# Transformer block with causal attention, context cross-attention and routed mixture of experts

A Trainium2 kernel in raw Bass, and a series of changes to it. Each change is traced through the code, then its result is given.

For each of four batches the kernel runs causal attention in 16 steps of four heads, and beside them it walks numbered places of the previous batch's context cross-attention and routing. The last batch's cross-attention runs beside the first blocks of a shared expert, followed by the remaining shared blocks, the eight routed experts and a second shared pass over the tokens. The tensor engine multiplies and transposes into eight PSUM banks, the scalar engine makes exponentials, SiLU and high parts, the vector engine makes low parts, reductions and sums, and the sync engine loads tokens and weights by DMA. Weight buffers reuse the SBUF bytes of the closed attention buffers, and each weight is split into a high and a low F32R part. Every order between engines is made by counting semaphores with absolute targets such as `j * BA + BA`.

## The inputs

The reference program's inputs, by name, type and shape:

~~~text
x: float32 [4, 512, 512]
ctx_1024: float32 [4, 512, 256]
L0_attn_w_atten: float32 [1536, 512]
L0_attn_w_proj: float32 [512, 512]
L0_xattn_Wq: float32 [128, 256]
L0_xattn_bq: float32 [128]
L0_xattn_Wk: float32 [128, 256]
L0_xattn_bk: float32 [128]
L0_ffn_W_router: float32 [512, 8]
L0_ffn_We_gate: float32 [8, 512, 352]
L0_ffn_We_up: float32 [8, 512, 352]
L0_ffn_We_down: float32 [8, 352, 512]
L0_ffn_Ws_gate: float32 [512, 704]
L0_ffn_Ws_up: float32 [512, 704]
L0_ffn_Ws_down: float32 [704, 512]
~~~

## The kernel

This version passes the check below. Parts that the changes do not touch are left out, as marked.

~~~python
from contextlib import ExitStack
import numpy as np
import concourse.bass as bass
from concourse import mybir
P = 128
F32 = mybir.dt.float32
F32R = mybir.dt.float32r
I32 = mybir.dt.int32
ALU = mybir.AluOpType
ACT = mybir.ActivationFunctionType
AX_X = mybir.AxisListType.X
BATCHES, TOKENS, DIM = 4, 512, 512
CTX = 256
HEADS, HDIM = 16, 32
EXPERTS, EDIM = 8, 352
SHARED = 2
SLOTS = EXPERTS + SHARED
TT = TOKENS // P
TILES = BATCHES * TT
CC = DIM // P
GROUPS = HEADS * HDIM // P
GH = P // HDIM
STEPS = GROUPS * TT
BT = 256
BA = BT // P
BLOCKS = BATCHES * TOKENS // BT
ROUTED_BLOCKS = 2 * BLOCKS + EXPERTS - 1
SLOT_COLS = (ROUTED_BLOCKS + 1) * BA
GU_SIZE, D_SIZE = SLOTS * 2 * DIM * EDIM, SLOTS * EDIM * DIM
EXP_LAG, DIVIDE_LAG, TURN_LAG, WEIGH_LAG = 1, 2, 3, 4
HCHUNKS = [(f * P, min(P, EDIM - f * P)) for f in range((EDIM + P - 1) // P)]
NF = len(HCHUNKS)
EPS = 1e-5
SCALE = float(HDIM) ** -0.5
MASKED = -1e30
LOWEST = -3e38
def build(nc, x, ctxT, waT, wpT, wqT, wkT, bq, bk, wr, we, cosT, sinT, out):
    with ExitStack() as stack:
        def sb(name, shape, dt=F32):
            return stack.enter_context(nc.sbuf_tensor(name, shape, dt))
        def sem(name):
            return stack.enter_context(nc.semaphore(name))
# ... lines 43 to 48 left out
        xn3_d = nc.dram_tensor("xn3_d", [BATCHES * TOKENS, DIM], F32).ap()
        token_d = nc.dram_tensor("token_d", [SLOT_COLS * P, 1], I32).ap()
        y_d = nc.dram_tensor("y_d", [(ROUTED_BLOCKS + 1) * BT, DIM], F32).ap()
        attention = stack.enter_context(ExitStack())
        def sb(name, shape, dt=F32):
            return attention.enter_context(nc.sbuf_tensor(name, shape, dt))
        wa_sb = sb("wa_sb", [P, CC, 3 * DIM])
        cos_sb = sb("cos_sb", [P, TOKENS])
        sin_sb = sb("sin_sb", [P, TOKENS])
        xnT = sb("xnT", [P, CC, TOKENS])
        rope_a = [sb(f"rope_a{i}", [P, TOKENS]) for i in range(2)]
        rope_b = [sb(f"rope_b{i}", [P, TOKENS]) for i in range(2)]
        room = 3 * (2 * CC * EDIM + NF * DIM) - (CC * 3 * DIM + 2 * TOKENS + CC * TOKENS + 4 * TOKENS)
        sb("spare", [P, room])
        mask = sb("mask", [P, TOKENS])
        v_sb = sb("v_sb", [P, TT, DIM])
        qs = sb("qs", [3 * HDIM, 2, GH, TOKENS], F32R)
        ks = sb("ks", [3 * HDIM, 2, GH, TOKENS], F32R)
        assert WEIGH_LAG == TT
        probs = [sb(f"probs{i}", [P, GH, (i + 1) * P]) for i in range(TT)]
        probsT = [sb(f"probsT{i}", [P, GH, (TT - 1 + i) * P]) for i in range(2)]
        mx = sb("mx", [P, 2, GH])
        nb = sb("nb", [P, 2, GH])
        sums = sb("sums", [P, 2, GH])
        rsum = sb("rsum", [P, 2, GH])
        ctx_sb = sb("ctx_sb", [P, CTX // P, TOKENS])
        wp_sb = sb("wp_sb", [P, CC, DIM])
        wq_sb = sb("wq_sb", [P, CTX // P, P])
# ... lines 77 to 96 left out
        r_sc = sb("r_sc", [P, TT, EXPERTS])
        r_t = sb("r_t", [P, TT, EXPERTS])
        r_m = sb("r_m", [P, TT])
        r_oh = sb("r_oh", [P, TT, EXPERTS])
        attention.close()
        def sb(name, shape, dt=F32):
            return stack.enter_context(nc.sbuf_tensor(name, shape, dt))
        gu_raw = sb("gu_raw", [P, 2 * CC, EDIM])
        d_raw = sb("d_raw", [P, NF, DIM])
        gu_hi, d_hi, gu_lo, d_lo = [], [], [], []
        for k in range(2):
            gu_hi.append(sb(f"gu_hi{k}", [P, 2 * CC, EDIM], F32R))
            d_hi.append(sb(f"d_hi{k}", [P, NF, DIM], F32R))
            gu_lo.append(sb(f"gu_lo{k}", [P, 2 * CC, EDIM], F32R))
            d_lo.append(sb(f"d_lo{k}", [P, NF, DIM], F32R))
        sg = sb("sg", [P, NF, BT])
        hf = sb("hf", [P, NF, BT])
        h_hi = sb("h_hi", [P, NF, BT], F32R)
        h_lo = sb("h_lo", [P, NF, BT], F32R)
        y_sb = sb("y_sb", [P, BA, DIM])
        class Path:
            def __init__(self, name):
                self.x = sb(name + "_x", [P, BA, DIM])
                self.xT_hi = sb(name + "_xT_hi", [P, CC, BT], F32R)
# ... lines 121 to 157 left out
        ps = stack.enter_context(nc.psum_tensor("ps", [P, 8, 512], F32))
        S_BANK, T_BANK, O_BANK, QK_BANK, X_BANK = 0, 2, 4, 5, 6
        XT_BANK, Y_BANK, COUNT_BANK = 3, 5, 7
        CTX_QK = 0
        LN2_TURNS = {2: (0, 1), 4: (2, 3)}
        ENERGIES = {6: (0, 1), 12: (2, 3)}
        E_MAX, E_EXP, E_DIVIDE, E_TURN, E_COPY = 1, 2, 3, 4, 5
        MIXES = {18: (0,), 19: (1,), 20: (2,), 21: (3,)}
        LN3_TURNS = {24: (0, 1), 26: (2, 3)}
        ROUTE = 28
        CROSS_PLACES = ROUTE + 2
        NEXT_NORM = 27
        NEXT_TURNS = {31: (0, 1), 33: (2, 3)}
        NEXT_QK = {35: 0, 37: 1}
        SPLIT_PLACES = (28, 30, 32, 34, 36, 38)
        EARLY_BLOCKS, EARLY_PERIOD = 4, 7
        EARLY_GU = {1: 0, 2: 1, 3: 2}
        EARLY_TURN = 4
        EARLY_Y = {7: 0, 8: 1}
        EARLY_PLACES = (EARLY_BLOCKS - 1) * EARLY_PERIOD + 10
        QK_PLACES = {0: 0, 2: 1}
        def early(place, steps):
            for j in range(EARLY_BLOCKS):
                if place - j * EARLY_PERIOD in steps:
                    yield j, steps[place - j * EARLY_PERIOD]
        def later(steps, by):
            return {place + by: value for place, value in steps.items()}
        def places(step, head):
            return (2 * step + head // 2,) if head % 2 == 1 else ()
        def later_group(place):
# ... lines 188 to 259 left out
        def pass_wait(eng):
            eng.nop().then_inc(waited, 1)
        W_LOADS = 7
        STACK = 2 * 3 * GH * 16
        ROUTER_LINKS = 19
        def weight_chunks(gu, d):
            return ([gu[:, i:i + 2, :] for i in range(0, 2 * CC, 2)] +
                    [d[:, 0:NF - 1, :], d[0:HCHUNKS[-1][1], NF - 1, :]])
        WC = CC + 2
        RAW = 3 * 16
        def block_range(eng, e):
            lo = eng.value_load(first_i[0:1, bass.ds(e, 1)], min_val=0, max_val=ROUTED_BLOCKS - 1)
            hi = eng.value_load(first_i[0:1, bass.ds(e + 1, 1)], min_val=1, max_val=ROUTED_BLOCKS)
            return lo, hi
# ... lines 274 to 277 left out
        NCTX = CTX // P
        block = stack.enter_context(nc.Block())
        @block.sync
        def _(sp):
# ... lines 282 to 285 left out
            def stack_heads(b, g):
                for i, (stacks, parts) in enumerate(((qs, (rope_b, rope_b, rope_a)), (ks, (rope_b, rope_a, rope_b)))):
                    sp.wait_ge(rope_done, b * (2 * GROUPS) + (2 * g + i + 1))
                    for j, part in enumerate(parts):
                        for h in range(GH):
                            sp.dma_start(stacks[j * HDIM:(j + 1) * HDIM, g % 2, h, :].bitcast(F32),
                                         part[i][h * HDIM:(h + 1) * HDIM, :]).then_inc(stacked, 16)
            def store_xn3(p, ln):
                sp.wait_ge(ln_xn, ln * TT + TT)
# ... lines 295 to 303 left out
            for loaded, moves in loads:
                if loaded is w_loaded:
                    stack_heads(0, 0)
                for dst, src in moves:
                    sp.dma_start(dst, src).then_inc(loaded, 16)
            gu_v = we[0:GU_SIZE].rearrange("(r p n) -> p r n", p=P, n=EDIM)
            d_v = we[GU_SIZE:GU_SIZE + D_SIZE].rearrange("(r n) -> r n", n=DIM)
            def load_weights(s):
                if not isinstance(s, int) or s:
                    sp.wait_ge(lo_made, s * WC)
                f0, fn = HCHUNKS[-1]
                sp.dma_start(gu_raw[:], gu_v[:, bass.ds(s * (2 * CC), 2 * CC), :]).then_inc(raw_loaded, 16)
                sp.dma_start(d_raw[:, 0:NF - 1, :], d_v[bass.ds(s * EDIM, (NF - 1) * P), :]
                             .rearrange("(f p) n -> p f n", p=P)).then_inc(raw_loaded, 16)
                sp.dma_start(d_raw[0:fn, NF - 1, :], d_v[bass.ds(s * EDIM + f0, fn), :]).then_inc(raw_loaded, 16)
            def beside(b, p, last=False):
                if p is not None:
# ... lines 321 to 332 left out
            beside(BATCHES - 1, BATCHES - 2, last=True)
            def load_tokens(block):
                sp.dma_start(shared.x[:], xn3_v[:, bass.ds(block * BA, BA), :]).then_inc(shared.x_loaded, 16)
            load_context(BATCHES - 1)
            sp.wait_ge(yT_done, BATCHES * GROUPS)
            load_tokens(0)
            load_weights(1)
            for j in range(EARLY_BLOCKS):
                sp.wait_ge(shared.x_turned, j * BA + BA)
                load_tokens(j + 1)
            store_xn3(BATCHES - 1, BATCHES * 3 - 1)
            sp.wait_ge(consts_b, 6)
            sp.dma_start(token_d.rearrange("(p n) o -> p (n o)", p=P), table_zero[:]).then_inc(table_cleared, 16)
            sp.wait_ge(xn3_stored, 16 * BATCHES + 1)
            for j in range(EARLY_BLOCKS, EARLY_BLOCKS + 2):
                sp.wait_ge(shared.x_turned, j * BA + BA)
                load_tokens(j + 1)
            load_weights(2)
            with sp.Fori(EARLY_BLOCKS + 2, BLOCKS) as j:
                sp.wait_ge(shared.x_turned, j * BA + BA)
                load_tokens((j + 1) % BLOCKS)
            sp.wait_ge(slots_ready, 1)
            def store_blocks(e):
                lo, hi = block_range(sp, e)
                with sp.Fori(lo, hi) as j:
                    sp.wait_ge(routed.y_out, j * BA + (BA + 2))
                    sp.dma_start(y_d[bass.ds(j * BT, BT), :].rearrange("(a p) d -> p a d", p=P), y_sb[:])\
                        .then_inc(y_stored, 16)
            with sp.Fori(0, EXPERTS - 1) as e:
                load_weights(e + 3)
                store_blocks(e)
            store_blocks(EXPERTS - 1)
            total = sp.value_load(first_i[0:1, EXPERTS:EXPERTS + 1], min_val=1, max_val=ROUTED_BLOCKS)
            with sp.Fori(total, ROUTED_BLOCKS + 1) as j:
                sp.dma_start(y_d[bass.ds(j * BT, BT), :].rearrange("(a p) d -> p a d", p=P),
                             zero_row[:].unsqueeze(1).to_broadcast([P, BA, DIM])).then_inc(y_stored, 16)
            with sp.Fori(0, BLOCKS) as j:
                sp.wait_ge(shared.x_turned, j * BA + (BLOCKS + 1) * BA)
                load_tokens((j + 1) % BLOCKS)
                sp.wait_ge(tile_done, j + 1)
                sp.dma_start(out_v[:, bass.ds(j * BA, BA), :], acc[:, bass.ds(j * BA, BA), :]).then_inc(stored, 16)
            sp.wait_ge(stored, 16 * BLOCKS)
        @block.gpsimd
        def _(pool):
            nc.gpsimd.memset(ident[:], 0.0).then_inc(zeroed, 1)
            nc.gpsimd.memset(mask[:], 0.0).then_inc(zeroed, 1)
            nc.gpsimd.memset(power[:], -0.5).then_inc(zeroed, 1)
            pool.wait_ge(zeroed, 3)
            nc.gpsimd.affine_select(out=ident[:], in_=ident[:], compare_op=ALU.not_equal, fill=1.0, base=0,
                                    pattern=[[-1, P]], channel_multiplier=1).then_inc(consts, 1)
            diag = mask[:, TOKENS - P:TOKENS]
            nc.gpsimd.affine_select(out=diag, in_=diag, compare_op=ALU.is_ge, fill=MASKED, base=0,
                                    pattern=[[-1, P]], channel_multiplier=1).then_inc(consts, 1)
            nc.gpsimd.iota(iota8[:], pattern=[[0, TT], [1, EXPERTS]], base=0, channel_multiplier=0,
                           allow_small_or_imprecise_dtypes=True).then_inc(consts, 1)
            def root(ln):
                pool.wait_ge(ln_var, ln + 1)
# ... lines 390 to 400 left out
            pool.wait_ge(xn3_stored, 16 * BATCHES + 1)
            nc.gpsimd.memset(table_zero[:], 0).then_inc(consts_b, 1)
            nc.gpsimd.memset(tri[:], 1.0).then_inc(zeroed, 1)
            nc.gpsimd.memset(ones[:], 1.0).then_inc(consts_b, 1)
            nc.gpsimd.memset(zero_row[:], 0.0).then_inc(consts_b, 1)
            nc.gpsimd.iota(tok_i[:], pattern=[[P, TILES]], base=0, channel_multiplier=1).then_inc(consts_b, 1)
            nc.gpsimd.iota(steps[:], pattern=[[0, EXPERTS], [BT, BLOCKS - 1]], base=BT, channel_multiplier=0,
                           allow_small_or_imprecise_dtypes=True).then_inc(consts_b, 1)
            pool.wait_ge(zeroed, 4)
            nc.gpsimd.affine_select(out=tri[:], in_=tri[:], compare_op=ALU.is_ge, fill=0.0, base=-1,
                                    pattern=[[1, P]], channel_multiplier=-1).then_inc(consts_b, 1)
            pool.wait_ge(slots_ready, 1)
            pool.wait_ge(table_cleared, 16)
# ... lines 414 to 430 left out
            with pool.Fori(0, EXPERTS // 2) as pair:
                for k in range(2):
                    e = pair * 2 + k
                    lo, hi = block_range(pool, e)
                    with pool.Fori(lo, hi) as j:
                        pool.wait_ge(routed.x_turned, j * BA + BA)
                        pass_wait(pool)
                        gather(j + 1)
# ... lines 439 to 452 left out
        def _(act):
            def copy_turned(dst, ln, tiles):
                for t in tiles:
                    act.wait_ge(ln_tr, ln * TT + t + 1)
                    nc.scalar.copy(dst[:, :, t * P:(t + 1) * P],
                                   ps[:, X_BANK + t % 2, :].rearrange("p (c n) -> p c n", c=CC)).then_inc(ln_xnT, 1)
            def exponentials(b, n, h):
                w = (n % TT + 1) * P
                if h == 0:
                    act.wait_ge(nb_done, b * STEPS + n + 1)
                pr = probs[n % TT][:, h, 0:w]
                nc.scalar.activation(pr, pr, ACT.Exp, bias=nb[:, n % 2, h:h + 1], scale=SCALE,
                                     accum_out=sums[:, n % 2, h:h + 1]).then_inc(exp_done, 1)
            def copy_probsT(b, n, h):
                w = (n % TT + 1) * P
                if n >= 2 and h == 0:
                    act.wait_ge(pv_mm, b * STEPS + n - 1)
                act.wait_ge(pT_mm, b * HEADS * TT + GH * n + h + 1)
                nc.scalar.copy(probsT[n % 2][:, h, 0:w], ps[:, T_BANK + h % 2, 0:w]).then_inc(pT_done, 1)
            def copy_yT(b, n):
                if n % TT == TT - 1:
                    act.wait_ge(pv_mm, b * STEPS + n + 1)
                    nc.scalar.copy(yT[:, n // TT, :], ps[:, O_BANK, :]).then_inc(yT_done, 1)
            def cross(p, ln, place):
                if place == CTX_QK + 1:
                    for i, dst in enumerate((q2, k2)):
                        act.wait_ge(qk2_mm, p * 2 + i + 1)
                        nc.scalar.activation(dst[:], ps[:, X_BANK + i, :], ACT.Identity, bias=bias_sb[:, i:i + 1],
                                             scale=1.0).then_inc(qk2_done, 1)
                copy_turned(xn_xT, ln, LN2_TURNS.get(place - 1, ()))
                for t in ENERGIES.get(place - E_EXP, ()):
                    act.wait_ge(e_nb, p * TT + t + 1)
                    nc.scalar.activation(att[:, t % 2, :], ps[:, X_BANK + t % 2, :], ACT.Exp, bias=a_nb[:, t:t + 1],
                                         scale=1.0, accum_out=a_sums[:, t:t + 1]).then_inc(e_exp, 1)
                for t in ENERGIES.get(place - E_COPY, ()):
                    act.wait_ge(aT_mm, p * TT + t + 1)
                    nc.scalar.copy(attT[:, :, t * P:(t + 1) * P],
                                   ps[:, X_BANK + t % 2, :].rearrange("p (c n) -> p c n", c=TT)).then_inc(aT_done, 1)
                copy_turned(xn_xT, ln + 1, LN3_TURNS.get(place - 1, ()))
                if place == ROUTE + 1:
                    act.wait_ge(r_shift, p + 1)
                    nc.scalar.activation(r_sc[:], r_t[:], ACT.Exp).then_inc(r_exp, 1)
            def high_part(n, buf, i):
                src, dst = weight_chunks(gu_raw, d_raw)[i], weight_chunks(gu_hi[buf], d_hi[buf])[i]
                nc.scalar.copy(dst, src).then_inc(hi_made, 1)
            def attend(b, p, last=False):
                for t in range(TT):
                    act.wait_ge(v_mm, b * TT + t + 1)
                    nc.scalar.copy(v_sb[:, t, :], ps[:, X_BANK + t % 2, :]).then_inc(v_done, 1)
                for r in range(STEPS + WEIGH_LAG):
                    for h in range(GH):
                        if 0 <= r - EXP_LAG < STEPS:
                            exponentials(b, r - EXP_LAG, h)
                        if 0 <= r - TURN_LAG < STEPS:
                            copy_probsT(b, r - TURN_LAG, h)
                        for place in places(r, h):
                            if p is not None:
                                cross(p, b * 3 - 1, place)
                            if place - 1 in NEXT_TURNS and not last:
                                act.wait_ge(qk_mm, b * (2 * GROUPS) + 2 * GROUPS)
                                copy_turned(xnT, b * 3 + 1, NEXT_TURNS[place - 1])
                            if place in SPLIT_PLACES and last:
                                if place == SPLIT_PLACES[0]:
                                    act.wait_ge(raw_loaded, RAW)
                                    act.wait_ge(stacked, BATCHES * GROUPS * STACK)
                                high_part(0, 0, SPLIT_PLACES.index(place))
                    if 0 <= r - WEIGH_LAG < STEPS:
                        copy_yT(b, r - WEIGH_LAG)
            copy_turned(xnT, 0, range(TT))
            attend(0, None)
            act.wait_ge(w_loaded, 16 * W_LOADS)
            with act.Fori(1, BATCHES - 1) as b:
                attend(b, b - 1)
            attend(BATCHES - 1, BATCHES - 2, last=True)
            def split(n, buf):
                act.wait_ge(slot_done, n - 1)
                act.wait_ge(raw_loaded, n * RAW + RAW)
                for i in range(WC):
                    high_part(n, buf, i)
            def turn(path, block):
                for a in range(BA):
                    act.wait_ge(path.x_turned, block * BA + a + 1)
                    nc.scalar.copy(path.xT_hi[:, :, a * P:(a + 1) * P],
                                   ps[:, XT_BANK + a, :].rearrange("p (c n) -> p c n", c=CC)).then_inc(path.xT_hi_done, 1)
            def silu_chunk(path, j, f):
                fn = HCHUNKS[f][1]
                act.wait_ge(path.gu_mm, j * NF + f + 1)
                nc.scalar.activation(sg[0:fn, f, :], ps[0:fn, f, 0:BT], ACT.Silu).then_inc(path.sg_done, 1)
            def hidden_high(path, j, f):
                fn = HCHUNKS[f][1]
                act.wait_ge(path.h_done, j * NF + NF + f + 1)
                nc.scalar.copy(h_hi[0:fn, f, :], hf[0:fn, f, :]).then_inc(path.h_hi_done, 1)
            def silu(path, j):
                for f in range(NF + 1):
                    if f < NF:
                        silu_chunk(path, j, f)
                    if f >= 1:
                        hidden_high(path, j, f - 1)
                turn(path, j + 1)
            turn(shared, 0)
            for place in range(EARLY_PLACES):
                cross(BATCHES - 1, 3 * BATCHES - 2, place)
                for j, f in early(place, later(EARLY_GU, 1)):
                    silu_chunk(shared, j, f)
                for j, f in early(place, later(EARLY_GU, 2)):
                    hidden_high(shared, j, f)
                for j, _ in early(place, {EARLY_TURN + 1: 0}):
                    turn(shared, j + 1)
            for j in range(EARLY_BLOCKS, EARLY_BLOCKS + 2):
                silu(shared, j)
            act.wait_ge(raw_loaded, 2 * RAW)
            for i in range(WC):
                high_part(1, 1, i)
            with act.Fori(EARLY_BLOCKS + 2, BLOCKS) as j:
                silu(shared, j)
            turn(routed, 0)
            act.wait_ge(slots_ready, 1)
            with act.Fori(0, EXPERTS // 2) as pair:
                for k in range(2):
                    split(pair * 2 + (k + 2), k)
                    lo, hi = block_range(act, pair * 2 + k)
                    with act.Fori(lo, hi) as j:
                        silu(routed, j)
# ... lines 576 to 578 left out
        def _(pe):
# ... lines 580 to 591 left out
            def project_qk(b, g, i):
                e = 2 * g + i
                if not isinstance(b, int) or b or e:
                    pe.wait_ge(qk_used, b * (2 * GROUPS) + e)
                for c in range(CC):
                    col = i * DIM + g * P
# ... lines 598 to 600 left out
            def scores(b, n, h):
                g, i = divmod(n, TT)
                w = max((i + 1) * P, 2 * P)
                if h == 0:
                    pe.wait_ge(stacked, b * (GROUPS * STACK) + (g + 1) * STACK)
                if n or h >= 2:
                    pe.wait_ge(s_masked, b * HEADS * TT + GH * n + h - 1)
                nc.tensor.matmul(ps[:, S_BANK + h % 2, 0:w], qs[:, g % 2, h, i * P:(i + 1) * P],
                                 ks[:, g % 2, h, 0:w],
                                 start=True, stop=True).then_inc(s_mm, 1)
            def turn_probs(b, n, h):
                pe.wait_ge(p_ready, b * HEADS * TT + GH * n + h + 1)
# ... lines 613 to 618 left out
            def weigh(b, n, j):
                g, i = divmod(n, TT)
                if j == 0:
                    pe.wait_ge(pT_done, b * HEADS * TT + GH * n + GH)
                    if i == 0 and g >= 1:
                        pe.wait_ge(yT_done, b * GROUPS + g)
                for h in range(GH):
                    last = nc.tensor.matmul(ps[h * HDIM:(h + 1) * HDIM, O_BANK, i * P:(i + 1) * P],
# ... lines 627 to 631 left out
            def project_out(p, free):
                pe.wait_ge(yT_done, p * GROUPS + GROUPS)
                for semaphore, value in free:
                    pe.wait_ge(semaphore, value)
# ... lines 636 to 642 left out
            def cross(p, ln, place, free=None):
                if place == CTX_QK:
                    pe.wait_ge(ctx_loaded, p * 16 + 16)
                    pe.wait_ge(free[0], free[1])
                    for i, w in enumerate((wq_sb, wk_sb)):
                        for c in range(NCTX):
                            last = nc.tensor.matmul(ps[:, X_BANK + i, :], w[:, c, :], ctx_sb[:, c, :],
                                                    start=(c == 0), stop=(c == NCTX - 1))
                        last.then_inc(qk2_mm, 1)
                turn_ln(ln, LN2_TURNS.get(place, ()), [(qk2_done, p * 2 + 1), (qk2_done, p * 2 + 2)])
                for t in ENERGIES.get(place, ()):
                    if t < 2:
                        pe.wait_ge(ln_xnT, ln * TT + TT)
                    else:
                        pe.wait_ge(aT_done, p * TT + t - 1)
                    nc.tensor.matmul(ps[:, X_BANK + t % 2, :], q2[:, t * P:(t + 1) * P], k2[:], start=True, stop=True)\
                        .then_inc(e_mm, 1)
                for t in ENERGIES.get(place - E_TURN, ()):
                    pe.wait_ge(a_ready, p * TT + t + 1)
                    for c in range(TT):
                        last = nc.tensor.transpose(ps[:, X_BANK + t % 2, c * P:(c + 1) * P],
                                                   att[:, t % 2, c * P:(c + 1) * P], ident[:])
                    last.then_inc(aT_mm, 1)
                for t in MIXES.get(place, ()):
                    if t < 2:
                        pe.wait_ge(aT_done, p * TT + TT)
                    else:
                        pe.wait_ge(xm_added, p * TT + t - 1)
                    for c in range(TT):
                        last = nc.tensor.matmul(ps[:, X_BANK + t % 2, :], xn_xT[:, c, t * P:(t + 1) * P], attT[:, c, :],
                                                start=(c == 0), stop=(c == TT - 1))
                    last.then_inc(xm_mm, 1)
                turn_ln(ln + 1, LN3_TURNS.get(place, ()), [(xm_added, p * TT + TT - 1), (xm_added, p * TT + TT)])
                if place == ROUTE:
                    pe.wait_ge(ln_xnT, (ln + 1) * TT + TT)
                    for t in range(TT):
                        for c in range(CC):
                            last = nc.tensor.matmul(ps[:, X_BANK, t * EXPERTS:(t + 1) * EXPERTS],
                                                    xn_xT[:, c, t * P:(t + 1) * P], wr_sb[:, c, :],
                                                    start=(c == 0), stop=(c == CC - 1))
                    last.then_inc(r_mm, 1)
# ... lines 684 to 731 left out
            project_out(BATCHES - 1, [(r_shift, BATCHES - 1), (ln_xnT, (3 * BATCHES - 3) * TT + TT)])
            def turn(path, block):
                pe.wait_ge(path.x_loaded, block * (16 * path.loads) + 16 * path.loads)
                for a in range(BA):
                    for c in range(CC):
                        last = nc.tensor.transpose(ps[:, XT_BANK + a, c * P:(c + 1) * P], path.x[:, a, c * P:(c + 1) * P],
                                                   ident[:])
                    last.then_inc(path.x_turned, 1)
            def gate_up(path, j, buf, f):
                f0, fn = HCHUNKS[f]
                pe.wait_ge(path.h_done, j * NF + f + 1)
                for m in range(2):
                    terms = [(w, xT, m * CC + c, c) for w, xT in ((gu_hi[buf], path.xT_hi), (gu_lo[buf], path.xT_hi),
                                                                  (gu_hi[buf], path.xT_lo)) for c in range(CC)]
                    for i, (w, xT, r, c) in enumerate(terms):
                        last = nc.tensor.matmul(ps[0:fn, f, m * BT:(m + 1) * BT], w[:, r, f0:f0 + fn], xT[:, c, :],
                                                start=(i == 0), stop=(i == len(terms) - 1))
                last.then_inc(path.gu_mm, 1)
            def down(buf, f, a, bank):
                fn = HCHUNKS[f][1]
                for i, (h, w) in enumerate(((h_hi, d_hi[buf]), (h_hi, d_lo[buf]), (h_lo, d_hi[buf]))):
                    last = nc.tensor.matmul(ps[:, bank, :], h[0:fn, f, a * P:(a + 1) * P], w[0:fn, f, :],
                                            start=(f == 0 and i == 0), stop=(f == NF - 1 and i == 2),
                                            skip_group_check=True)
                return last
            def expert(path, j, buf):
                pe.wait_ge(path.xT_done, j * BA + BA)
                for f in range(NF):
                    gate_up(path, j, buf, f)
                turn(path, j + 1)
                pe.wait_ge(path.y_out, j * BA + BA)
                for f in range(NF):
                    pe.wait_ge(path.hT_done, j * NF + f + 1)
                    for a in range(BA):
                        last = down(buf, f, a, Y_BANK + a)
                        if f == NF - 1:
                            last.then_inc(path.y_mm, 1)
            turn(shared, 0)
            for place in range(EARLY_PLACES):
                cross(BATCHES - 1, 3 * BATCHES - 2, place, (proj_added, BATCHES * TT))
                for j, f in early(place, EARLY_GU):
                    if f == 0:
                        pe.wait_ge(lo_made, WC)
                        pe.wait_ge(shared.xT_done, j * BA + BA)
                    gate_up(shared, j, 0, f)
                for j, _ in early(place, {EARLY_TURN: 0}):
                    turn(shared, j + 1)
                for j, a in early(place, EARLY_Y):
                    pe.wait_ge(shared.hT_done, j * NF + NF)
                    pe.wait_ge(shared.y_out, j * BA + (BA + a))
                    for f in range(NF):
                        last = down(0, f, a, Y_BANK)
                    last.then_inc(shared.y_mm, 1)
            pe.wait_ge(r_shift, BATCHES)
            pe.wait_ge(consts_b, 6)
            pe.wait_ge(both_done, 1)
            flat = both[:].rearrange("p t e -> p (t e)")
            nc.tensor.matmul(ps[:, COUNT_BANK, 0:P], tri[:], flat, start=True, stop=True)
            nc.tensor.matmul(ps[:, COUNT_BANK, P:2 * P], ones[:], flat, start=True, stop=True).then_inc(count_mm, 1)
            with pe.Fori(EARLY_BLOCKS, BLOCKS) as j:
                expert(shared, j, 0)
            pe.wait_ge(shared.xT_done, (BLOCKS + 1) * BA)
            turn(routed, 0)
            pe.wait_ge(shared.y_out, (BLOCKS + 1) * BA)
            pe.wait_ge(slots_ready, 1)
            with pe.Fori(0, EXPERTS // 2) as pair:
                for k in range(2):
                    pe.wait_ge(lo_made, pair * (2 * WC) + WC * (k + 2))
# ... lines 800 to 811 left out
        def _(dve):
# ... lines 813 to 837 left out
            ROPE_LINKS = 5
            def rope(b, g, i):
                e = 2 * g + i
                if not isinstance(b, int) or b or g:
                    dve.wait_ge(stacked, b * (GROUPS * STACK) + g * STACK)
                links = b * (2 * GROUPS * ROPE_LINKS) + e * ROPE_LINKS
                raw, low, high = ps[:, QK_BANK, :], rope_a[i], rope_b[i]
                dve.wait_ge(qk_mm, b * (2 * GROUPS) + e + 1)
                pass_wait(dve)
                nc.vector.stream_shuffle(low[:], raw, swap).then_inc(rope_link, 1)
# ... lines 848 to 916 left out
            def cross(p, ln, place):
                for t in ENERGIES.get(place - E_MAX, ()):
                    dve.wait_ge(e_mm, p * TT + t + 1)
                    nc.vector.tensor_reduce(a_mx[:, t:t + 1], ps[:, X_BANK + t % 2, :], AX_X, ALU.max)\
                        .then_inc(e_max, 1)
                    dve.wait_ge(e_max, p * TT + t + 1)
                    nc.vector.tensor_scalar(a_nb[:, t:t + 1], a_mx[:, t:t + 1], -1.0, None, ALU.mult)\
                        .then_inc(e_nb, 1)
                for t in ENERGIES.get(place - E_DIVIDE, ()):
                    dve.wait_ge(e_exp, p * TT + t + 1)
                    nc.vector.reciprocal(a_rsum[:, t:t + 1], a_sums[:, t:t + 1]).then_inc(e_rsum, 1)
                    dve.wait_ge(e_rsum, p * TT + t + 1)
                    nc.vector.tensor_scalar(att[:, t % 2, :], att[:, t % 2, :], a_rsum[:, t:t + 1], None,
                                            ALU.mult).then_inc(a_ready, 1)
                mixed = MIXES.get(place - 1, ())
                add_to_residual(p, mixed, xm_mm, xm_added)
                if TT - 1 in mixed:
                    normalise(p, ln + 1, None)
                if place == ROUTE + 1:
                    route(p)
            def low_part(n, buf, i):
                dve.wait_ge(hi_made, n * WC + (i + 1))
                src, high, dst = (weight_chunks(gu, d)[i] for gu, d in
                                  ((gu_raw, d_raw), (gu_hi[buf], d_hi[buf]), (gu_lo[buf], d_lo[buf])))
                nc.vector.tensor_tensor(dst, src, high.bitcast(F32), ALU.subtract).then_inc(lo_made, 1)
            def attend(b, p, last=False):
                if p is not None:
                    add_to_residual(p, range(TT), proj_mm, proj_added)
                    normalise(p, b * 3 - 1, None)
                for r in range(STEPS + WEIGH_LAG):
                    for h in range(GH):
                        if 0 <= r - DIVIDE_LAG < STEPS:
                            divide(b, r - DIVIDE_LAG, h)
                        if r < STEPS:
                            mask_and_max(b, r, h)
                        for place in places(r, h):
                            for g, i in later_group(place - 1):
                                rope(b, g, i)
                            if p is not None:
                                cross(p, b * 3 - 1, place)
                            if place == NEXT_NORM and not last:
                                if p is None:
                                    dve.wait_ge(w_loaded, 16 * W_LOADS)
                                normalise(b + 1, b * 3 + 1, None if p is None else b * 16 + 1)
                            if place - 1 in NEXT_QK and not last:
                                rope(b + 1, 0, NEXT_QK[place - 1])
                            if place in SPLIT_PLACES and last:
                                low_part(0, 0, SPLIT_PLACES.index(place))
# ... lines 965 to 986 left out
            def count_tokens():
                dve.wait_ge(xn3_stored, 16 * BATCHES + 1)
                nc.vector.tensor_tensor(both[:], onehot[:, 0], onehot[:, 1], ALU.add).then_inc(both_done, 1)
                link(nc.vector.memset(before[:, 0, :], 0.0))
                link(nc.vector.memset(first[:, 0:1], 0.0))
                dve.wait_ge(count_mm, 1)
                dve.wait_ge(consts_b, 6)
                link(nc.vector.tensor_copy(tots[:], ps[:, COUNT_BANK, P:2 * P].rearrange("p (t e) -> p t e", e=EXPERTS)))
                for t in range(TILES):
                    link(nc.vector.tensor_tensor(before[:, t + 1, :], before[:, t, :], tots[:, t, :], ALU.add))
            def place_experts():
                link(nc.vector.tensor_tensor(more[:], before[:, TILES, :].unsqueeze(2)
                                             .to_broadcast([P, EXPERTS, BLOCKS - 1]), steps[:], ALU.is_gt))
                link(nc.vector.tensor_reduce(nblk[:], more[:], AX_X, ALU.add))
                link(nc.vector.tensor_scalar(nblk[:], nblk[:], 1.0, None, ALU.add))
                for e in range(EXPERTS):
                    link(nc.vector.tensor_tensor(first[:, e + 1:e + 2], first[:, e:e + 1], nblk[:, e:e + 1], ALU.add))
                link(nc.vector.tensor_copy(first_i[:], first[:]))
                link(nc.vector.tensor_scalar(first_row[:], first[:, 0:EXPERTS], float(BT), None, ALU.mult))
                link(nc.vector.tensor_tensor(row[:], within, before[:, 0:TILES, :], ALU.add))
                link(nc.vector.tensor_tensor(row[:], row[:], first_row[:].unsqueeze(1)
                                             .to_broadcast([P, TILES, EXPERTS]), ALU.add))
                for k in range(2):
                    link(nc.vector.tensor_tensor(both[:], onehot[:, k], row[:], ALU.mult))
                    link(nc.vector.tensor_reduce(row_k[:, k, :], both[:], AX_X, ALU.add))
                link(nc.vector.tensor_copy(slot_i[:], row_k[:]))
                link(nc.vector.tensor_scalar(place_lo[:], slot_i[:], P - 1, None, ALU.bitwise_and))
                link(nc.vector.tensor_scalar(place_hi[:], slot_i[:], P.bit_length() - 1, None,
                                             ALU.arith_shift_right))
                nc.vector.scalar_tensor_tensor(out=place_i[:], in0=place_lo[:], scalar=float(SLOT_COLS),
                                               in1=place_hi[:], op0=ALU.mult, op1=ALU.add).then_inc(slots_ready, 1)
            def turn(path, block):
                for a in range(BA):
                    dve.wait_ge(path.xT_hi_done, block * BA + a + 1)
                    cols = slice(a * P, (a + 1) * P)
                    nc.vector.tensor_tensor(path.xT_lo[:, :, cols], ps[:, XT_BANK + a, :].rearrange("p (c n) -> p c n", c=CC),
                                            path.xT_hi[:, :, cols].bitcast(F32), ALU.subtract).then_inc(path.xT_done, 1)
            def gate_by_up(path, j, f):
                fn = HCHUNKS[f][1]
                dve.wait_ge(path.sg_done, j * NF + f + 1)
                nc.vector.tensor_tensor(hf[0:fn, f, :], sg[0:fn, f, :], ps[0:fn, f, BT:2 * BT], ALU.mult)\
                    .then_inc(path.h_done, 1)
            def hidden_low(path, j, f):
                fn = HCHUNKS[f][1]
                dve.wait_ge(path.h_hi_done, j * NF + f + 1)
                nc.vector.tensor_tensor(h_lo[0:fn, f, :], hf[0:fn, f, :], h_hi[0:fn, f, :].bitcast(F32),
                                        ALU.subtract).then_inc(path.hT_done, 1)
            def expert(path, j, put):
                for f in range(NF + 1):
                    if f < NF:
                        gate_by_up(path, j, f)
                    if f >= 1:
                        hidden_low(path, j, f - 1)
                turn(path, j + 1)
                for a in range(BA):
                    dve.wait_ge(path.y_mm, j * BA + a + 1)
                    put(a)
            def tile_of(j, a):
                return acc[:, bass.ds(j * BA + a, 1), :].rearrange("p o d -> p (o d)")
            def adder(j, bank):
                def add(a):
                    tile = tile_of(j, a)
                    nc.vector.tensor_tensor(tile, tile, ps[:, bank(a), :], ALU.add).then_inc(shared.y_out, 1)
                return add
# ... lines 1051 to 1053 left out
                    dve.wait_ge(shared.y_mm, j * BA + a + 1)
                    adder(j, lambda a: Y_BANK)(a)
                cross(BATCHES - 1, 3 * BATCHES - 2, place)
                for j, f in early(place, later(EARLY_GU, 1)):
                    gate_by_up(shared, j, f)
                for j, f in early(place, later(EARLY_GU, 2)):
                    hidden_low(shared, j, f)
                for j, _ in early(place, {EARLY_TURN + 1: 0}):
                    turn(shared, j + 1)
            count_tokens()
            j = EARLY_BLOCKS
            expert(shared, j, adder(j, lambda a: Y_BANK + a))
            place_experts()
            expert(shared, j + 1, adder(j + 1, lambda a: Y_BANK + a))
            for i in range(WC):
                low_part(1, 1, i)
            with dve.Fori(EARLY_BLOCKS + 2, BLOCKS) as j:
                expert(shared, j, adder(j, lambda a: Y_BANK + a))
            dve.nop().then_inc(slot_done, 1)
            turn(routed, 0)
            with dve.Fori(0, EXPERTS // 2) as pair:
                for k in range(2):
# ... lines 1076 to 1084 left out
                    dve.nop().then_inc(slot_done, 1)
            dve.wait_ge(shared.y_out, (BLOCKS + 1) * BA)
            with dve.Fori(0, BLOCKS) as j:
                def add(a):
                    tile = tile_of(j, a)
                    nc.vector.tensor_tensor(tile, tile, ps[:, Y_BANK + a, :], ALU.add).then_inc(shared.y_out, 1)
                expert(shared, j + BLOCKS, add)
                dve.wait_ge(shared.y_out, j * BA + (BLOCKS + 2) * BA)
                for k in range(2):
                    for a in range(BA):
# ... lines 1095 to 1104 left out
def rope_tables():
# ... lines 1106 to 1108 left out
    sign = np.tile(np.array([-1.0, 1.0], np.float32), HDIM // 2)
    cos = np.cos(angle)[:, by_feature].T
    sin = (np.sin(angle)[:, by_feature] * sign).T
    return (np.ascontiguousarray(np.tile(cos, (GH, 1)), np.float32),
            np.ascontiguousarray(np.tile(sin, (GH, 1)), np.float32))
def kernel(**inputs):
# ... lines 1115 to 1135 left out
    args = [nc.dram_tensor(k, v.shape, mybir.dt.from_np(v.dtype), kind="ExternalInput").ap() for k, v in arrays.items()]
    out = nc.dram_tensor("out", (BATCHES * TOKENS, DIM), F32, kind="ExternalOutput").ap()
# ... lines 1138 to 1141 left out
~~~

## The check

Each version is built for the chip and then run in the instruction-level simulator with its race detector on. The run must end, and the outputs must be finite and agree with the reference within bounds. A version can fail by a data race (a PSUM bank conflict among them), a semaphore race, a deadlock, NaN or inf, wrong values, a read of memory that it has not written, or a refusal by the build. The simulator fills memory that was never written with NaN and refuses most reads of bytes that still belong to an earlier tile.

## Change 1, to the kernel above

~~~diff
--- before.py
+++ after.py
@@ -533,37 +533,23 @@
                 for a in range(BA):
                     act.wait_ge(path.x_turned, block * BA + a + 1)
                     nc.scalar.copy(path.xT_hi[:, :, a * P:(a + 1) * P],
-                                   ps[:, XT_BANK + a, :].rearrange("p (c n) -> p c n", c=CC)).then_inc(path.xT_hi_done, 1)
-            def silu_chunk(path, j, f):
-                fn = HCHUNKS[f][1]
-                act.wait_ge(path.gu_mm, j * NF + f + 1)
-                nc.scalar.activation(sg[0:fn, f, :], ps[0:fn, f, 0:BT], ACT.Silu).then_inc(path.sg_done, 1)
-            def hidden_high(path, j, f):
-                fn = HCHUNKS[f][1]
-                act.wait_ge(path.h_done, j * NF + NF + f + 1)
-                nc.scalar.copy(h_hi[0:fn, f, :], hf[0:fn, f, :]).then_inc(path.h_hi_done, 1)
+                                   ps[:, 3 + a, :].rearrange("p (c n) -> p c n", c=CC)).then_inc(path.xT_hi_done, 1)
             def silu(path, j):
                 for f in range(NF + 1):
                     if f < NF:
-                        silu_chunk(path, j, f)
+                        fn = HCHUNKS[f][1]
+                        act.wait_ge(path.gu_mm, j * NF + f + 1)
+                        nc.scalar.activation(sg[0:fn, f, :], ps[0:fn, f, 0:BT], ACT.Silu).then_inc(path.sg_done, 1)
                     if f >= 1:
-                        hidden_high(path, j, f - 1)
+                        fn = HCHUNKS[f - 1][1]
+                        act.wait_ge(path.h_done, j * NF + NF + f)
+                        nc.scalar.copy(h_hi[0:fn, f - 1, :], hf[0:fn, f - 1, :]).then_inc(path.h_hi_done, 1)
                 turn(path, j + 1)
             turn(shared, 0)
-            for place in range(EARLY_PLACES):
-                cross(BATCHES - 1, 3 * BATCHES - 2, place)
-                for j, f in early(place, later(EARLY_GU, 1)):
-                    silu_chunk(shared, j, f)
-                for j, f in early(place, later(EARLY_GU, 2)):
-                    hidden_high(shared, j, f)
-                for j, _ in early(place, {EARLY_TURN + 1: 0}):
-                    turn(shared, j + 1)
-            for j in range(EARLY_BLOCKS, EARLY_BLOCKS + 2):
-                silu(shared, j)
             act.wait_ge(raw_loaded, 2 * RAW)
             for i in range(WC):
                 high_part(1, 1, i)
-            with act.Fori(EARLY_BLOCKS + 2, BLOCKS) as j:
+            with act.Fori(0, BLOCKS) as j:
                 silu(shared, j)
             turn(routed, 0)
             act.wait_ge(slots_ready, 1)
~~~

The change removes the early loop and the two unrolled blocks from the scalar engine, which now makes `high_part(1, 1, i)` directly after `turn(shared, 0)` and runs `silu` for all shared blocks in one loop. Two things are to be checked: whether `qk2_done` and `e_exp` still receive the last batch's increments the other engines await, and whether `gu_hi[1]` is written only over bytes no longer in use.

On the scalar engine `qk2_done` and `e_exp` rise inside `cross`, by two and by four per batch. Its remaining calls are `cross(p, b * 3 - 1, place)` in `attend`, with p = 0, 1 and 2, so the counts end at 6 and 12. The tensor engine still runs `cross(BATCHES - 1, 3 * BATCHES - 2, place, ...)`, and at place 2 its `turn_ln` is given `(qk2_done, p * 2 + 1)`, which is 7 for p = 3.

`gu_hi[1]` lies at words 13056 to 15872, over `mask`, `v_sb` and 256 words of `qs`. The last `copy_yT` waits for `pv_mm` 64, so step 15 has been scored and weighed before `high_part(1, 1, i)`. That place holds.

The tensor engine therefore stops at place 2 with `gate_up(shared, 0, 0, 0)` the only `gate_up` issued, and `gu_mm` stands at 1. The scalar engine in `silu(shared, 0)` waits for `gu_mm` 2, which lies behind that stop. The vector engine waits for `sg_done` 2 from the scalar engine. The missing `e_exp` increments would matter only from place 9. No engine can move.

Verdict: it deadlocks.

Result: the version deadlocked.

~~~text
DeadlockException: Deadlock detected!
simulate(): machine quiescent with 27 timeline(s) still parked — deadlock:
  core 0 I-2084: parked on SemWait { wait: SyncWait { sync_type: semaphore, id: 104, ant_name: Some("shared_gu_mm"), wait_mode: sem_ge_reg, wait_value: None, wait_reg: Some("Activation_tmp_2081") }, receive_overhead_ns: 8 }
  core 0 I-2086: parked on DeviceAcquire { device: Engine { engine: Activation, component: WAIT_STAGE }, role: OTHER, parts: DeviceParts { mask: 65535, mode: 0 } }
  core 0 I-446: parked on SemWait { wait: SyncWait { sync_type: semaphore, id: 101, ant_name: Some("shared_x_turned"), wait_mode: sem_ge_imm, wait_value: Some(4), wait_reg: None }, receive_overhead_ns: 0 }
[cut]
~~~

## Change 2, to the kernel above

~~~diff
--- before.py
+++ after.py
@@ -344,13 +344,10 @@
             sp.wait_ge(consts_b, 6)
             sp.dma_start(token_d.rearrange("(p n) o -> p (n o)", p=P), table_zero[:]).then_inc(table_cleared, 16)
             sp.wait_ge(xn3_stored, 16 * BATCHES + 1)
-            for j in range(EARLY_BLOCKS, EARLY_BLOCKS + 2):
-                sp.wait_ge(shared.x_turned, j * BA + BA)
-                load_tokens(j + 1)
-            load_weights(2)
-            with sp.Fori(EARLY_BLOCKS + 2, BLOCKS) as j:
+            for j in range(EARLY_BLOCKS, BLOCKS):
                 sp.wait_ge(shared.x_turned, j * BA + BA)
                 load_tokens((j + 1) % BLOCKS)
+            load_weights(2)
             sp.wait_ge(slots_ready, 1)
             def store_blocks(e):
                 lo, hi = block_range(sp, e)
~~~

The change unrolls the sync engine's remaining first-pass `load_tokens` calls into one Python loop and moves `load_weights(2)` behind them. Two things are to be checked: whether every `shared.x_turned` count awaited in that loop can be reached before `load_weights(2)` is issued, and whether the weights of `load_weights(2)` reach `gu_raw` and `d_raw` after slot 1's last read and before `split(2, 0)` needs them.

The loop waits for `shared.x_turned` 10, 12, 14 and 16 and loads blocks 5, 6, 7 and 0. The tensor engine's early loop turns blocks 1 to 4, which gives 10, and `expert(shared, j, 0)` for j = 4, 5 and 6 turns blocks 5, 6 and 7, which gives 12, 14 and 16. Each of these turns needs tokens loaded one trip earlier and weights from buffer 0. The vector engine's `low_part(1, 1, i)`, which stand before its own `expert(shared, 6, ...)`, need `hi_made` 12, made from slot 1; `load_weights(1)` was issued long before. Nothing awaited here depends on slot 2.

`load_weights(2)` waits for `lo_made` 12: six low parts of slot 0 and six of slot 1. Each low part waits for its high part, so that count covers both engines' last reads of `gu_raw` and `d_raw`.

`split(2, 0)` stands after `silu(shared, 7)`, and waits for `raw_loaded` 144. The sync engine has by then loaded block 0 again for `turn(shared, 8)`, and its next work is the three slot-2 DMAs, issued before its wait on `slots_ready`. The 144 is reached.

Verdict: it passes the check.

Result: the version passed the check.

## Change 3, to the kernel above

~~~diff
--- before.py
+++ after.py
@@ -170,7 +170,7 @@
         NEXT_TURNS = {31: (0, 1), 33: (2, 3)}
         NEXT_QK = {35: 0, 37: 1}
         SPLIT_PLACES = (28, 30, 32, 34, 36, 38)
-        EARLY_BLOCKS, EARLY_PERIOD = 4, 7
+        EARLY_BLOCKS, EARLY_PERIOD = 5, 7
         EARLY_GU = {1: 0, 2: 1, 3: 2}
         EARLY_TURN = 4
         EARLY_Y = {7: 0, 8: 1}
~~~

The change raises `EARLY_BLOCKS` from 4 to 5, so a fifth shared block runs beside the last batch's cross attention and every range derived from the constant shifts. Two things are to be checked: whether `load_tokens(5)` in the sync engine's early loop reads only `xn3_d` rows already stored, and whether the unrolled blocks and the one-trip `Fori(7, 8)` loops keep the engines' block counts in agreement.

A batch has 512 rows and a block 256, so blocks 4 and 5 are both batch 2, while blocks 6 and 7 are batch 3. The early loop's new trip, j = 4, waits for `x_turned` 10 and issues `load_tokens(5)`. `store_xn3(BATCHES - 1, BATCHES * 3 - 1)`, still behind the loop, stores batch 3 only. The count `16 * BATCHES + 1` allots one 16-count store to each batch, and the kernel already reads block 4 of batch 2 in this loop at j = 3. What orders that read after batch 2's store orders the later read of block 5.

`EARLY_PLACES` becomes 38. Block 4 has `gate_up` at places 29, 30 and 31, its successor's turn at 32 and `down` at 35 and 36, all inside the range and at the same period of 7.

Afterwards the scalar and vector engines unroll blocks 5 and 6 and loop over 7, and the tensor engine's `Fori` covers 5, 6 and 7, turning 6, 7 and 8. The sync engine waits for 12 and 14 to load 6 and 7, issues `load_weights(2)`, then waits for 16 to load block 0. All engines agree on eight blocks.

Verdict: it passes the check.

Result: the version passed the check.

## Change 4, on top of change 2

~~~diff
--- before.py
+++ after.py
@@ -170,11 +170,12 @@
         NEXT_TURNS = {31: (0, 1), 33: (2, 3)}
         NEXT_QK = {35: 0, 37: 1}
         SPLIT_PLACES = (28, 30, 32, 34, 36, 38)
-        EARLY_BLOCKS, EARLY_PERIOD = 4, 7
+        EARLY_BLOCKS, EARLY_PERIOD = 5, 7
         EARLY_GU = {1: 0, 2: 1, 3: 2}
         EARLY_TURN = 4
         EARLY_Y = {7: 0, 8: 1}
         EARLY_PLACES = (EARLY_BLOCKS - 1) * EARLY_PERIOD + 10
+        COUNT_PLACE = ROUTE + 2
         QK_PLACES = {0: 0, 2: 1}
         def early(place, steps):
             for j in range(EARLY_BLOCKS):
@@ -363,11 +364,16 @@
             with sp.Fori(total, ROUTED_BLOCKS + 1) as j:
                 sp.dma_start(y_d[bass.ds(j * BT, BT), :].rearrange("(a p) d -> p a d", p=P),
                              zero_row[:].unsqueeze(1).to_broadcast([P, BA, DIM])).then_inc(y_stored, 16)
-            with sp.Fori(0, BLOCKS) as j:
-                sp.wait_ge(shared.x_turned, j * BA + (BLOCKS + 1) * BA)
-                load_tokens((j + 1) % BLOCKS)
+            def store_out(j):
                 sp.wait_ge(tile_done, j + 1)
                 sp.dma_start(out_v[:, bass.ds(j * BA, BA), :], acc[:, bass.ds(j * BA, BA), :]).then_inc(stored, 16)
+            sp.wait_ge(shared.x_turned, (BLOCKS + 1) * BA)
+            load_tokens(1)
+            with sp.Fori(0, BLOCKS - 1) as j:
+                sp.wait_ge(shared.x_turned, j * BA + (BLOCKS + 2) * BA)
+                load_tokens((j + 2) % BLOCKS)
+                store_out(j)
+            store_out(BLOCKS - 1)
             sp.wait_ge(stored, 16 * BLOCKS)
         @block.gpsimd
         def _(pool):
@@ -766,6 +772,13 @@
             turn(shared, 0)
             for place in range(EARLY_PLACES):
                 cross(BATCHES - 1, 3 * BATCHES - 2, place, (proj_added, BATCHES * TT))
+                if place == COUNT_PLACE:
+                    pe.wait_ge(consts_b, 6)
+                    pe.wait_ge(both_done, 1)
+                    flat = both[:].rearrange("p t e -> p (t e)")
+                    nc.tensor.matmul(ps[:, COUNT_BANK, 0:P], tri[:], flat, start=True, stop=True)
+                    nc.tensor.matmul(ps[:, COUNT_BANK, P:2 * P], ones[:], flat, start=True, stop=True)\
+                        .then_inc(count_mm, 1)
                 for j, f in early(place, EARLY_GU):
                     if f == 0:
                         pe.wait_ge(lo_made, WC)
@@ -779,12 +792,6 @@
                     for f in range(NF):
                         last = down(0, f, a, Y_BANK)
                     last.then_inc(shared.y_mm, 1)
-            pe.wait_ge(r_shift, BATCHES)
-            pe.wait_ge(consts_b, 6)
-            pe.wait_ge(both_done, 1)
-            flat = both[:].rearrange("p t e -> p (t e)")
-            nc.tensor.matmul(ps[:, COUNT_BANK, 0:P], tri[:], flat, start=True, stop=True)
-            nc.tensor.matmul(ps[:, COUNT_BANK, P:2 * P], ones[:], flat, start=True, stop=True).then_inc(count_mm, 1)
             with pe.Fori(EARLY_BLOCKS, BLOCKS) as j:
                 expert(shared, j, 0)
             pe.wait_ge(shared.xT_done, (BLOCKS + 1) * BA)
@@ -1057,10 +1064,11 @@
                     hidden_low(shared, j, f)
                 for j, _ in early(place, {EARLY_TURN + 1: 0}):
                     turn(shared, j + 1)
-            count_tokens()
+                if place == COUNT_PLACE:
+                    count_tokens()
+                    place_experts()
             j = EARLY_BLOCKS
             expert(shared, j, adder(j, lambda a: Y_BANK + a))
-            place_experts()
             expert(shared, j + 1, adder(j + 1, lambda a: Y_BANK + a))
             for i in range(WC):
                 low_part(1, 1, i)
~~~

The change sets `EARLY_BLOCKS` to 5, moves the counting matmuls, `count_tokens` and `place_experts` to `COUNT_PLACE` in the early loop, and loads final-pass tokens one block further ahead of `store_out`. Two things are to be checked: whether the waits on `xn3_stored`, `both_done` and `count_mm` at `COUNT_PLACE` can all be met with `COUNT_BANK` free, and whether each final-pass `load_tokens` follows the turning of the block it replaces.

`COUNT_PLACE` is 30. The sync engine's early loop needs `x_turned` 10 at most, given by the turn of block 4 at place 25; then `store_xn3` needs `ln_xn` 48, from `normalise` at place 22. So `xn3_stored` is met without place 30, and the gpsimd constants behind it raise `consts_b` to 6. Before `count_tokens`, the vector engine's `gate_by_up(shared, 4, 0)` needs `sg_done` 13, which the scalar engine makes from the `gate_up` of place 29. It then raises `both_done`, the tensor engine, waiting at place 30, raises `count_mm`, and the vector engine goes on.

`COUNT_BANK` 7 is `X_BANK + 1`, last used by the turns at places 24 and 26. At `ROUTE`, place 28, the tensor engine waits for `ln_xnT` 48, so the scalar engine's copies out are done. The routing matmuls use bank 6 and the early `down` bank 5.

In the final pass, `load_tokens(1)` waits for 18, block 8 turned. Trip j waits for `j * BA + (BLOCKS + 2) * BA`, 20 to 32, so block j + 9 is turned before `(j + 2) % BLOCKS` replaces it. The eight loads are 1 to 7 and 0, and `store_out` covers all eight blocks.

Verdict: it passes the check.

Result: the version passed the check.

## Change 5, on top of change 4

~~~diff
--- before.py
+++ after.py
@@ -792,6 +792,12 @@
                     for f in range(NF):
                         last = down(0, f, a, Y_BANK)
                     last.then_inc(shared.y_mm, 1)
+            pe.wait_ge(r_shift, BATCHES)
+            pe.wait_ge(consts_b, 6)
+            pe.wait_ge(both_done, 1)
+            flat = both[:].rearrange("p t e -> p (t e)")
+            nc.tensor.matmul(ps[:, COUNT_BANK, 0:P], tri[:], flat, start=True, stop=True)
+            nc.tensor.matmul(ps[:, COUNT_BANK, P:2 * P], ones[:], flat, start=True, stop=True).then_inc(count_mm, 1)
             with pe.Fori(EARLY_BLOCKS, BLOCKS) as j:
                 expert(shared, j, 0)
             pe.wait_ge(shared.xT_done, (BLOCKS + 1) * BA)
~~~

The change adds, after the tensor engine's early loop, a second copy of the two counting matmuls into `COUNT_BANK` with their waits, while the copy at `COUNT_PLACE` remains. Two things are to be checked: whether `both` is ordered between the second copy's reads and the writes of `place_experts`, and whether the vector engine has finished reading the first results in `COUNT_BANK` before the second copy writes there.

`both` is written in `count_tokens` and twice in `place_experts`, which the vector engine runs at place 30. The second copy's own waits, `r_shift` 4, `consts_b` 6 and `both_done` 1, do not cover `place_experts`. But the tensor engine first passes place 35, where `down` for block 4 waits `pe.wait_ge(shared.hT_done, j * NF + NF)`, a count of 15. The fifteenth increment comes from `hidden_low(shared, 4, 2)`, at place 33 on the vector engine. The Trainium skill's PSUM page calls that engine's queue strict FIFO. So both writes of `place_experts` precede the second copy's reads of `both`.

The same count orders `COUNT_BANK`. The `tots` copy and the use of `within` belong to `count_tokens` and `place_experts`, both called once, at place 30, before `hidden_low(shared, 4, 2)`. The second matmuls therefore write bank 7 after its results were taken.

What they leave there comes from the overwritten `both`, but the sums already sit in `tots`, `before` and `row`. `count_mm` rises to 2 while `count_tokens` waits for 1. The shared blocks that follow use banks 0 to 6.

Verdict: it passes the check.

Result: the version passed the check.
